# A change to a kernel

A Trainium2 kernel in raw Bass. Each change is traced through the code before it is run; then its result is given, and at the end why.

## The inputs

The reference program's inputs, by name, type and shape:

~~~text
x: float32 [64, 64, 128]
ctx_1024: float32 [64, 64, 128]
g_xattn: float32 [2]
g_ffn: float32 [2]
L0_xattn_Wq: float32 [128, 128]
L0_xattn_Wk: float32 [128, 128]
L0_xattn_Wv: float32 [128, 128]
L0_xattn_Wo: float32 [128, 128]
L0_ffn_ln1_w: float32 [2, 128]
L0_ffn_ln1_b: float32 [2, 128]
L0_ffn_ln2_w: float32 [2, 128]
L0_ffn_ln2_b: float32 [2, 128]
L0_ffn_wq: float32 [2, 128, 128]
L0_ffn_wk: float32 [2, 128, 128]
L0_ffn_wv: float32 [2, 128, 128]
L0_ffn_wo: float32 [2, 128, 128]
L0_ffn_bq: float32 [2, 128]
L0_ffn_bk: float32 [2, 128]
L0_ffn_bv: float32 [2, 128]
L0_ffn_bo: float32 [2, 128]
L0_ffn_gate_w: float32 [2, 128, 8]
L0_ffn_gate_b: float32 [2, 8]
L0_ffn_e_w1: float32 [2, 8, 128, 512]
L0_ffn_e_b1: float32 [2, 8, 512]
L0_ffn_e_w2: float32 [2, 8, 512, 128]
L0_ffn_e_b2: float32 [2, 8, 128]
L1_xattn_Wi_w: float32 [8, 384]
L1_xattn_Wi_b: float32 [8]
L1_xattn_Wf_w: float32 [8, 384]
L1_xattn_Wf_b: float32 [8]
L1_xattn_gn_w: float32 [128]
L1_xattn_gn_b: float32 [128]
L1_ffn_weight_int8: int8 [128, 128]
L1_ffn_weight_scale: float32 [128, 1]
L1_ffn_bias: float32 [128]
~~~

## The kernel

This version passes the check below. Parts that the changes do not touch are left out, as marked.

~~~python
from contextlib import ExitStack
import concourse.bass as bass
from concourse import mybir
P = 128
NSEQ, SEQ, D = 64, 64, 128
TOK = NSEQ * SEQ
NT = TOK // P
SPT = P // SEQ
HEADS, HD = 16, 8
MH, MHD = 8, 16
NE, DFF = 8, 512
CH = DFF // P
BLK = 512
NB = TOK // BLK
SUB = BLK // P
LAYERS = 2
# ... lines 17 to 41 left out
GROUP = 2
NGROUP = NT // GROUP
LAND = 3
LEAD = GROUP + LAND
AHEAD = GROUP + 5
RING = 8
ACT_GROUPS = 4
HALF = NT // 2
# ... lines 50 to 95 left out
def straight(steps, hooks=(), n=NT):
    hooks = dict(hooks)
    for i in range(n + max(step[0] for step in steps)):
        if i in hooks:
            hooks[i]()
        for step in steps:
            t = i - step[0]
            if 0 <= t < n:
                step[1](t, t % 2, *(t % buffers for buffers in step[2:]))
# ... lines 105 to 141 left out
def build(nc, A, out):
    with ExitStack() as ctx:
# ... lines 144 to 151 left out
        x_res = sb("x_res", [P, NT * D])
        inner_all = sb("inner_all", [P, TOK + QN])
        h_all = sb("h_all", [P, TOK + QN])
        inner, h_t = inner_all[:, 0:TOK], h_all[:, 0:TOK]
# ... lines 156 to 158 left out
        wx = sb("wx", [P, 4, D])
        V_END = VBUFS * SPT * HEADS * (HD + 1)
        W_END = V_END + LAYERS * 4 * D
# ... lines 162 to 166 left out
        wself = shared[:, V_END:W_END].rearrange("p (l k d) -> p l k d", l=LAYERS, k=4)
# ... lines 168 to 182 left out
        tg = sb("tg", [P, 4])
# ... lines 184 to 187 left out
        ones_row = sb("ones_row", [1, P])
# ... lines 189 to 200 left out
        before = sb("before", [NSEQ, NSEQ])
# ... lines 202 to 225 left out
        obias = sb("obias", [P, LAYERS, D])
# ... lines 227 to 254 left out
        yts = sb("yts", [P, 2, P])
# ... lines 256 to 304 left out
        csum = sb("csum", [P, NT, MH])
# ... lines 306 to 327 left out
        ps_o = psum("ps_o", 512)
        ps_xa = psum("ps_xa", 1024)
        ps_x, ps_a = ps_xa[:, 0:512], ps_xa[:, 512:1024]
        ps_v = psum("ps_v", 512)
# ... lines 332 to 348 left out
        S = {n: sem(n) for n in names.split()}
# ... lines 350 to 361 left out
        CROSS, SELF0, PRE0, SELF1, PRE1, MLSTM = (k * NT for k in range(6))
# ... lines 363 to 372 left out
        CHUNK = NT // NCHUNK
# ... lines 374 to 428 left out
        def _(sp):
# ... lines 430 to 481 left out
            sp.wait_ge(S["xn_ready"], PRE0 + NT)
# ... lines 483 to 495 left out
            def fill_rhs(g):
                sp.dma_start(rhs_all[0:ROWS_IN, g * HALF:(g + 1) * HALF, :],
                             rhs_const[0:ROWS_IN, :, :].rearrange("p h n -> p (h n)").unsqueeze(1)
                             .to_broadcast([ROWS_IN, HALF, MH * SEQ])).then_inc(filled[g], 16)
            def fill_lhs(g):
                sp.dma_start(lhs_all[0:ROWS_IN, g * HALF * P:(g + 1) * HALF * P].rearrange("p (t c) -> p t c", c=P),
                             lhs_const[0:ROWS_IN, :].unsqueeze(1).to_broadcast([ROWS_IN, HALF, P])).then_inc(filled[g], 16)
# ... lines 503 to 522 left out
        def _(pool):
# ... lines 524 to 537 left out
            def head_mask(buf, hh, hd, width, rows_):
                for part_no in range(P // rows_):
                    part = buf[part_no * rows_:(part_no + 1) * rows_, :, :]
# ... lines 541 to 549 left out
            def routing_constants():
# ... lines 551 to 553 left out
                for half in range(2):
                    part = causal[half * 64:(half + 1) * 64, :, :]
                    select(part, [[0, 8], [-1, SEQ]], 0, 1, ALU.is_ge, NEG)
                fresh(pool.memset(causal_o[:, :, :], 0.0))
                for r in range(ROWGROUPS):
                    part = causal_o[r * 32:(r + 1) * 32, :, :]
                    select(part, [[0, KM_HEADS], [-1, SEQ]], 32 * ((r + 1) % 2), 1, ALU.is_ge, NEG)
# ... lines 561 to 577 left out
            def other_constants():
# ... lines 579 to 587 left out
                for s_ in range(SPT):
                    part = lhs_const[:, s_ * SEQ:(s_ + 1) * SEQ]
                    select(part, [[-1, SEQ]], 0, 1, ALU.not_equal, 1.0)
                    for j in range(TERMS):
                        select(part, [[0, SEQ]], -(ROW_M + SPT * j + s_), 1, ALU.not_equal, -1.0)
# ... lines 593 to 604 left out
                fresh(pool.iota(dump_col[:, :], pattern=[[0, NQUAD], [SEQ, QUAD]], base=TOK, channel_multiplier=0,
                                allow_small_or_imprecise_dtypes=True))
                fresh(pool.iota(col_off[:, :], pattern=[[0, NQUAD], [-SEQ, QUAD]], base=-TOK, channel_multiplier=SEQ,
                                allow_small_or_imprecise_dtypes=True))
                fresh(pool.memset(inner_all[:, TOK:TOK + QN], 0.0))
                fresh(pool.memset(h_all[:, TOK:TOK + QN], 0.0))
                CONSTS.append(n[0])
            def kbd_step(base):
                def fn(t, par):
                    pool.wait_ge(S["qk_ready"], base + t + 1)
                    for g in range(SPT):
                        i = pool.tensor_tensor(km[:, par, g, :, :],
                                               kts[:, par, g:g + 1, :].to_broadcast([P, KM_HEADS, SEQ]),
# ... lines 618 to 620 left out
            def inner_step(t, par):
                at = tile(inner, t)
                pool.tensor_tensor(at, tile(x_res, t), rstd[:, bass.ds(t, 1)].to_broadcast([P, D]), ALU.mult
# ... lines 624 to 626 left out
                pool.tensor_tensor(at, at, nbias[:, bass.ds(t, 1)].to_broadcast([P, D]), ALU.add
                                   ).then_inc(S["inner_ready"], 1)
                pool.wait_ge(S["inner_ready"], t + 1)
                pool.sem_inc(S["scores_begun"], 1)
                pool.tensor_tensor(at, at, obias[:, 0, :], ALU.add).then_inc(S["bias_added"], 1)
            def normalise(t, par):
                pool.wait_ge(S["rstd_ready"], CH_SELF1 + t // GROUP + 1)
# ... lines 634 to 645 stand in the diff
            def gather(t):
                seen(pool, S["turn_tr"], t + 1 - XBUFS)
                pool.indirect_dma_start(xg[:, t % XBUFS, :], None, x_d,
                                        bass.IndirectOffsetOnAxis(row_from[:, t:t + 1], 0)
                                        ).then_inc(xg_loaded[t % XBUFS], 16)
            def fetch(t, par):
# ... lines 652 to 661 left out
            pool.tensor_copy(slot_of[:, :, :], slot[:, :, :]).then_inc(S["slots_cast"], 1)
            pool.wait_ge(S["rows_known"], 1)
            pool.wait_ge(S["xa_stored"], 16)
            for t in range(NTURN):
                gather(t)
# ... lines 667 to 673 stand in the diff
                pool.tensor_copy(w2s[:, par, :].unsqueeze(1), w2[:, bass.ds(e, 1), :, :].rearrange("p e c d -> p e (c d)")
                                 ).then_inc(S["w2s_ready"], 1)
            pool.wait_ge(S["ffn_w_loaded"], 16 * 4)
            pool.wait_ge(S["tables_ready"], 1)
            def quad_rows(t, par):
                seen(pool, S["quad_hid"], t - 1)
                for g in range(QUAD):
                    q = pool.value_load(col_of[0:1, bass.ds(QUAD * t + g, 1)], min_val=0, max_val=TOK + QN - SEQ)
                    i = pool.tensor_copy(hs[:, par, g * SEQ:(g + 1) * SEQ], h_all[:, bass.ds(q, SEQ)])
                i.then_inc(S["hs_ready"], 1)
            pool.wait_ge(S["pre_sb"], 2 * NB)
            pipeline(pool, [(0, quad_rows), (1, second_weights)], NQUAD, 2)
            def operands(t, par, slot):
# ... lines 687 to 689 left out
                pool.tensor_tensor(km16[:, par, :, 2:4, :],
                                   h_t[:, bass.ds(t * P, P)].rearrange("p (s k) -> p s k", s=SPT).unsqueeze(2)
                                   .to_broadcast([P, SPT, 2, SEQ]),
                                   kmask4[:, 2:4, :].unsqueeze(1).to_broadcast([P, SPT, 2, SEQ]), ALU.mult)
# ... lines 694 to 703 left out
            x3 = x_res[:, :].rearrange("p (t d) -> p t d", d=D)
            pool.wait_ge(S["x_updated"], UPD["m"] + NCH)
            for q in range(NCH):
                pool.wait_ge(S["nbias_ready"], 3 + NCHUNK)
                pool.wait_ge(S["xn_ready"], NORM1 + (q + 1) * CHT)
                pool.tensor_tensor(x3[:, q * CHT:(q + 1) * CHT, :], x3[:, q * CHT:(q + 1) * CHT, :],
                                   rowb[:, R_B1:R_B1 + D].unsqueeze(1).to_broadcast([P, CHT, D]), ALU.add
                                   ).then_inc(S["biased"], 1)
            pool.wait_ge(S["biased"], NCH)
            def finish(t, par):
                pool.wait_ge(S["o1_ready"], t + 1)
                pool.tensor_tensor(x_res[:, bass.ds(t * QW, QW)], o1[:, par, :], x_res[:, bass.ds(t * QW, QW)], ALU.add
# ... lines 716 to 718 left out
        def _(act):
# ... lines 720 to 726 left out
            copied(wx[:, :, :].rearrange("p a d -> p (a d)"), ps_s[:, 0:4 * D])
            copied(rowb[:, 512:532], ps_v[:, 0:20])
            act.wait_ge(S["setup_copied"], 2)
            nc.scalar.activation(tg[:, :], rowb[:, R_G:R_G + 4], ACT.Tanh).then_inc(S["setup_copied"], 1)
            nc.scalar.preload_act_table_set("natural_log_exp_and_others")
            def take_over(t):
                seat = ps_a[:, 2 * P:4 * P]
                moves = {8: [(vec_t[:, :], seat[:, 0:78]), (wg_t[:, :, :], seat[:, 80:112].rearrange("p (a d) -> p a d", a=2)),
                             (w8t[:, :], seat[:, P:2 * P])],
                         9: [(rowb[:, 0:256], seat)], 10: [(rowb[:, 256:512], seat)],
                         11: [(obias[:, :, :].rearrange("p l d -> p (l d)"), seat)]}
                for dst, src in moves.get(t, ()):
                    nc.scalar.copy(dst, src).then_inc(S["setup_copied"], 1)
            def evac_t(base, l, vk, both):
                def fn(t, par):
                    act.wait_ge(S["xt_ready"], TB[base] + t + 1)
                    seen(act, S["v_proj"], ATT[base] + t)
                    if vk is None:
                        i = nc.scalar.copy(xcts[:, par, :, :].rearrange("p a k -> p (a k)"), ps_x[:, 0:2 * P])
                    else:
                        i = nc.scalar.activation(xts[:, par, :], ps_x[:, 0:P], ACT.Identity,
                                                 bias=vec(vk + 1, l), scale=vec(vk, l))
# ... lines 749 to 777 left out
            def exp_step(base):
                def fn(t, par):
                    act.wait_ge(S["shifted_ready"], ATT[base] + t + 1)
                    for half in range(2):
                        part = slice(512 * half, 512 * half + 512)
# ... lines 783 to 785 left out
            def evac_pt(base, half):
                def fn(t, par):
                    act.wait_ge(S["pt_ready"], 2 * ATT[base] + 2 * t + 1 + half)
                    nc.scalar.copy(probs_t[:, par, 512 * half:512 * half + 512], ps_v[:, :]).then_inc(S["pts_ready"], 1)
                return fn
            def evac_yt(base):
                def fn(t, par):
                    act.wait_ge(S["yt_ready"], ATT[base] + t + 1)
                    nc.scalar.copy(yts[:, par, :], ps_o[:, 2 * P:3 * P]).then_inc(S["yts_ready"], 1)
# ... lines 795 to 799 left out
            def pre_affine(g):
                act.wait_ge(S["pre_tr"], g + 1)
                seen(act, S["logits_ps"], g - 1)
                nc.scalar.activation(hx[:, g % 2, :], (ps_x, ps_a)[g % 2][:, :], ACT.Identity, bias=vec(3, 0),
                                     scale=vec(2, 0)).then_inc(S["pre_sb"], 1)
            def seq_affine(g):
                act.wait_ge(S["pre_tr"], NB + g + 1)
                nc.scalar.activation(h_t[:, g * BLK:(g + 1) * BLK], (ps_x, ps_a)[g % 2][:, :], ACT.Identity,
                                     bias=vec(3, 1), scale=vec(2, 1)).then_inc(S["pre_sb"], 1)
            def turn_affine(t, par):
                act.wait_ge(S["turn_tr"], t + 1)
                nc.scalar.activation(txs[:, par, :], (ps_x, ps_a)[par][:, 0:TURN], ACT.Identity, bias=vec(3, 0),
                                     scale=vec(2, 0)).then_inc(S["turn_x"], 1)
# ... lines 813 to 830 left out
            def route_exp(l, nr, nt):
# ... lines 832 to 835 left out
                nc.scalar.activation(e21[0:nr, 0:nt], e21[0:nr, 0:nt], ACT.Exp).then_inc(S["route_exp"], 1)
# ... lines 837 to 844 left out
            def act_onehots(n):
# ... lines 846 to 851 left out
                for a, j in enumerate(cols):
                    t = q + STRIDE * j
                    nc.scalar.activation(apart[:, n % 2, a, :], turn_col[:, :], ACT.Abs, bias=slot_half[:, c, t:t + 1],
                                         scale=-1.0).then_inc(S["apart_ready"], 1)
                act.wait_ge(S["apart_ready"], ACT_COLS * (n + 1))
                for a, j in enumerate(cols):
                    t = q + STRIDE * j
                    i = nc.scalar.activation(onehot_a[:, n % 2, j, :], apart[:, n % 2, a, :], ACT.Relu,
                                             bias=row_no[:, t:t + 1], scale=minus_row[:, t:t + 1])
# ... lines 861 to 870 left out
            straight([(0, group_root)] + attention(1, 1))
            def context_copy(g):
                act.wait_ge(S["cg_tr"], g + 1)
                nc.scalar.copy(ctx_t[:, g * BLK:(g + 1) * BLK], (ps_v, ps_o)[g % 2][:, :]).then_inc(S["cg_sb"], 1)
# ... lines 875 to 901 left out
            def m_norm(g):
                for t in range(g * SUB, (g + 1) * SUB):
                    nc.scalar.activation(tile(work, t), tile(x_res, t), ACT.Identity, bias=nbias[:, t:t + 1],
                                         scale=rstd[:, t:t + 1]).then_inc(S["xn_ready"], 1)
# ... lines 906 to 912 left out
            def softplus(g):
                part = gtmp[:, g * HALF:(g + 1) * HALF, :]
                act.wait_ge(S["gate_link"], g + 1)
                nc.scalar.activation(part, part, ACT.Exp).then_inc(S["gexp_ready"], 1)
                act.wait_ge(S["gexp_ready"], g + 1)
                nc.scalar.activation(part, part, ACT.Ln, bias=1.0).then_inc(S["gln_ready"], 1)
# ... lines 919 to 928 left out
            softplus(1)
            def queries(t, par):
                seen(act, S["scores_ready"], ATT["m"] + t - 1)
                for h in range(2):
                    i = nc.scalar.activation(km16[:, par, :, h, :], h_t[:, bass.ds(t * P, P)].rearrange("p (s k) -> p s k", s=SPT),
# ... lines 934 to 943 stand in the diff
            def copy_col(t, par):
                act.wait_ge(S["o_ready"], ATT["m"] + t + 1)
# ... lines 946 to 951 stand in the diff
                nc.scalar.activation(squares[:, par, :], tile(h_t, t), ACT.Square).then_inc(S["square_ready"], 1)
            pipeline(act, [(4, copy_col), (1, decay_exp), (5, square), (0, queries)])
            act.wait_ge(S["gve_ready"], 1)
            inverse_root(gtmp[:, :, :], lsig[:, :, :], lsig[:, :, :], scale=1.0 / MHD).then_inc(S["gstd_ready"], 1)
            for q in range(NCHUNK):
# ... lines 957 to 960 left out
                for t in range(a, b):
                    nc.scalar.activation(tile(inner, t), tile(x_res, t), ACT.Identity, bias=nbias[:, t:t + 1],
                                         scale=rstd[:, t:t + 1]).then_inc(S["xn_ready"], 1)
# ... lines 964 to 974 left out
        def _(pe):
            pe.wait_ge(S["pool_const"], CONSTS[0])
            pe.wait_ge(S["weights_loaded"], 16 * len(first_loads))
            def mm(o, a, b, start=True, stop=True):
                return nc.tensor.matmul(o, a, b, start=start, stop=stop, skip_group_check=True)
# ... lines 980 to 982 left out
            mm(ps_v[:, 0:20], ones_row[:, :], rows[:, 512:532]).then_inc(S["setup_t"], 1)
            pe.wait_ge(S["setup_copied"], 2)
            def keep_streaming(n):
                for _ in range(n):
                    mm(ps_s[:, 0:512], identb[:, :], causal[:, :, :].rearrange("p a b -> p (a b)"))
            def setup_piece(t):
                seat = ps_a[:, 2 * P:4 * P]
                if t == 8:
                    pe.wait_ge(S["dve_setup"], 2)
                    nc.tensor.transpose(seat[:, 0:78], vecs[:, :], ident[0:78, 0:78])
                    mm(seat[:, 80:96], wg_raw[:, 0, :], ident[0:16, 0:16])
                    mm(seat[:, 96:112], wg_raw[:, 1, :], ident[0:16, 0:16], True, False)
                    mm(seat[:, 96:112], wg_raw[:, 2, :], ident[0:16, 0:16], False, True)
                    nc.tensor.transpose(seat[:, P:2 * P], w8f[:, :], ident[:, :])
                elif t in (9, 10):
                    mm(seat, ones_row[:, :], rows[:, (t - 9) * 256:(t - 8) * 256])
                elif t == 11:
                    for l in range(LAYERS):
                        mm(seat[:, l * D:(l + 1) * D], vec(6, l).to_broadcast([P, P]), wself[:, l, 3, :], True, False)
                        mm(seat[:, l * D:(l + 1) * D], ones_row[:, :], rows[:, R_BO + l * D:R_BO + (l + 1) * D],
# ... lines 1003 to 1009 left out
            def transposes(base, nbase):
                def fn(t, par):
                    seen(pe, S["vbd_ready"], ATT[base] + t - 1)
                    pe.wait_ge(S["xn_ready"], nbase + t + 1)
                    nc.tensor.transpose(ps_x[:, 0:P], xn[:, par, :], ident[:, :]).then_inc(S["xt_ready"], 1)
                return fn
            def project(base, l):
                w = (lambda k: wx[:, k, :]) if l is None else (lambda k: wself[:, l, k, :])
                def fn(t, par):
                    pe.wait_ge(S["xts_ready"], TB[base] + t + 1)
                    if l is None and isinstance(t, int):
                        setup_piece(t)
                    mm(ps_a[:, P:2 * P], w(1), xts[:, par, :] if l is not None else cts[:, par, :])
                    mm(ps_a[:, 0:P], w(0), xts[:, par, :]).then_inc(S["proj_ready"], 1)
                return fn
            def project_v(base, l):
                w = (lambda k: wx[:, k, :]) if l is None else (lambda k: wself[:, l, k, :])
                def fn(t, par):
                    src = xts[:, par, :] if l is not None else cts[:, par, :]
                    wv = w(2).rearrange("p (j g d) -> p g j d", g=2, d=HD)
                    for s in range(SPT):
                        for g in range(2):
                            at = 2 * P + s * SEQ
                            i = mm(ps_x[64 * g:64 * g + 64, at:at + SEQ].rearrange("p (j d) -> p j d", d=HD),
# ... lines 1034 to 1036 left out
            def scores(base, masked):
                def fn(t, par):
# ... lines 1039 to 1041 left out
                    for half in range(2 if masked else 0):
                        for s in range(SPT):
                            for r in range(ROWGROUPS):
                                rows_, c = slice(32 * r, 32 * r + 32), 32 + 32 * r - 32 * half
                                mm(ps_h[64 * s:64 * s + 64, r, 0:KM_HEADS * SEQ], ident_pad[rows_, c:c + SEQ],
                                   (causal[rows_, 0:KM_HEADS, :] if half == r % 2 else causal_o[rows_, :, :])
                                   .rearrange("p a b -> p (a b)"), half == 0, False)
                    for s in range(SPT):
                        for r in range(ROWGROUPS):
                            rows_ = slice(32 * r, 32 * r + 32)
                            i = mm(ps_h[64 * s:64 * s + 64, r, 0:KM_HEADS * SEQ], qts[rows_, par, s * SEQ:(s + 1) * SEQ],
# ... lines 1053 to 1055 left out
            def transpose_probs(base, half):
                def fn(t, par):
                    pe.wait_ge(S["probs_ready"], 2 * ATT[base] + 2 * t + 1 + half)
                    seen(pe, S["pts_ready"], 2 * ATT[base] + 2 * t + half)
                    for q in range(HEADS // 4):
                        j = HEADS // 4 * half + q
                        i = nc.tensor.transpose(ps_v[:, q * P:(q + 1) * P], probs[:, par, j * P:(j + 1) * P], ident[:, :])
                    i.then_inc(S["pt_ready"], 1)
                return fn
            def weigh(base):
                def fn(t, par, slot):
                    seen(pe, S["x_updated"], UPD[base] + t)
                    for j in range(HEADS // 2):
                        if j == HEADS // 4:
                            pe.wait_ge(S["pts_ready"], 2 * ATT[base] + 2 * t + 2)
                        for s in range(SPT):
                            i = mm(ps_o[64 * s:64 * s + 64, j * 2 * (HD + 1):(j + 1) * 2 * (HD + 1)],
# ... lines 1073 to 1075 left out
                return fn
            def transpose_y(base):
                def fn(t, par):
                    pe.wait_ge(S["y_ready"], ATT[base] + t + 1)
                    nc.tensor.transpose(ps_o[:, 2 * P:3 * P], y[:, par, :], ident[:, :]).then_inc(S["yt_ready"], 1)
                return fn
# ... lines 1082 to 1088 stand in the diff
                return [(L_SCORES, scores(base, l is not None)),
                        (L_OUT, transpose_y(base)), (L_WEIGH, transpose_probs(base, 0)), (2, project(base, l)),
                        (1, ctx_transpose(base)) if l is None else None, (1, transposes(base, nbase)),
                        (L_OUT, out_project(base, l)), (L_WEIGH, transpose_probs(base, 1)), (2, project_v(base, l)),
                        (L_WEIGH, weigh(base), VBUFS)]
            def pre_transpose(g):
                pe.wait_ge(S["xn_ready"], PRE0 + (g + 1) * SUB)
                seen(pe, S["pre_sb"], g - 1)
                for q in range(SUB):
                    i = nc.tensor.transpose((ps_x, ps_a)[g % 2][:, q * P:(q + 1) * P], tile(h_t, g * SUB + q), ident[:, :])
                i.then_inc(S["pre_tr"], 1)
            def seq_transpose(g):
                pe.wait_ge(S["xn_ready"], PRE1 + (g + 1) * SUB)
                seen(pe, S["pre_sb"], NB + g - 1)
                for q in range(SUB):
# ... lines 1104 to 1106 left out
            def pre_logits(g):
                pe.wait_ge(S["pre_sb"], g + 1)
                for q in range(SUB):
                    t = (g * SUB + q) % HALF
                    i = mm((ps_o, ps_v)[2 * g // NB][:, t * NE:(t + 1) * NE + PAD], hx[:, g % 2, q * P:(q + 1) * P], gate_wide[:, :], False, True)
                i.then_inc(S["logits_ps"], 1)
            def ranks():
                pe.wait_ge(S["mask_ready"], 3)
                row_total = rank[:, :, NT - 1]
                mm(ps_a[:, 0:NE], lower[:, :], row_total)
                mm(ps_x[:, 0:NE], ones_b[:, :], row_total).then_inc(S["rank_ps"], 1)
            def invert(k):
                pe.wait_ge(S["onehots_ready"], k + 1)
                pe.wait_ge(S["act_onehots"], k + 1)
                for j in range(COLS):
                    i = mm(ps_v[:, 0:NTURN], onehot_b[:, k % 4, j, :], onehot_a[:, k % 2, j, :],
# ... lines 1123 to 1127 left out
            def turn_hidden(t, par):
                pe.wait_ge(S["turn_x"], t + 1)
                pe.wait_ge(S["turn_w1"], t + 1)
                for c in range(CH):
                    i = mm((ps_s, ps_t)[par][:, c * TURN:(c + 1) * TURN], tw1s[:, par, c * P:(c + 1) * P], txs[:, par, :])
                i.then_inc(S["turn_hid"], 1)
            def turn_second(t, par, slot_):
                pe.wait_ge(S["turn_gelu"], t + 1)
                if isinstance(t, int):
                    pe.wait_ge(S["turn_w2"], t + 1)
                    seen(pe, S["turn_y"], t - 1)
                for c in range(CH):
                    i = mm((ps_o, ps_v)[par][:, 0:D], gels[:, par, c * TURN:(c + 1) * TURN],
# ... lines 1141 to 1145 left out
            for bank in (ps_o, ps_v):
                mm(bank[:, 0:wide * NE].rearrange("p (t e) -> p t e", e=NE), ones_row[:, :],
                   rows[:, R_GB0:R_GB0 + NE].unsqueeze(1).to_broadcast([1, wide, NE]), True, False)
# ... lines 1149 to 1162 left out
            pipeline(pe, [step for step in attention(1, 1, SELF1) if step])
            def context_group(g):
                pe.wait_ge(ctx_loaded[g // (NB // 2)], 8 * NT + 16)
                seen(pe, S["cg_sb"], g - 1)
                for q in range(SUB):
# ... lines 1168 to 1186 left out
            mm(ps_a[0:NSEQ, 0:NE], hmean[:, :], gatew[:, 1, :]).then_inc(S["seqlog_ready"], 1)
            pe.wait_ge(S["route_link"], ROUTE_COUNTS)
            mm(ps_a[0:NSEQ, 0:NE], before[:, :], counts[:, :])
            mm(ps_a[:, NE:2 * NE], ones_seq[:, :], counts[:, :]).then_inc(S["place_ps"], 1)
# ... lines 1191 to 1193 left out
            pe.wait_ge(S["place_link"], 1)
            mm(ps_x[:, 2 * PLACES:2 * PLACES + NSEQ], b2w[:, :], cw_t[:, :]).then_inc(S["place_ps"], 1)
            pe.wait_ge(S["place_link"], PLACE_TABLES)
# ... lines 1197 to 1201 left out
            def quad_hidden(t, par):
                pe.wait_ge(S["hs_ready"], t + 1)
# ... lines 1204 to 1207 left out
            def quad_second(t, par):
# ... lines 1209 to 1211 left out
                for c in range(CH):
                    i = mm((ps_o, ps_v)[par][:, 0:QN], w2s[:, par, c * D:(c + 1) * D], gels[:, par, c * QN:(c + 1) * QN],
# ... lines 1214 to 1219 left out
            for g in range(2):
                mm(ps_t[:, 512 * g:512 * g + wide * 16].rearrange("p (t n) -> p t n", n=16), ones_row[:, :],
                   rows[:, R_GI:R_GI + 16].unsqueeze(1).to_broadcast([1, wide, 16]), True, False)
            pe.wait_ge(S["quad_added"], NQUAD)
            for b in range(NB):
                seen(pe, S["rows_added"], b - 1)
                for k in range(SUB):
                    c = (b * SUB + k) * P
                    i = nc.tensor.transpose(ps_s3[:, b % 2, k * P:(k + 1) * P], inner[:, c:c + P], ident[:, :])
                i.then_inc(S["rows_ps"], 1)
                context_gates(b)
            def x_group(g):
                if g < ACT_GROUPS:
                    pe.wait_ge(S["xn_ready"], MLSTM + (g + 1) * SUB)
                else:
                    pe.wait_ge(S["xd_ready"], (g + 1 - ACT_GROUPS) * SUB)
                seen(pe, S["xg_sb"], g - 1)
                for q in range(SUB):
# ... lines 1238 to 1240 left out
            def x_gates(g):
                pe.wait_ge(S["xg_sb"], g + 1)
                for t in range(g * SUB, (g + 1) * SUB):
# ... lines 1244 to 1249 left out
            def turn_inputs(g):
                pe.wait_ge(S["gi_ready"], g + 1)
                nc.tensor.transpose(ps_o[:, g * P:(g + 1) * P], flat(gates_i, g), ident[:, :]).then_inc(S["at_ps"], 1)
            def turn_forgets(g):
                pe.wait_ge(S["lsig_ready"], g + 1)
                nc.tensor.transpose(ps_v[:, g * P:(g + 1) * P], flat(lsig, g), ident[:, :]).then_inc(S["csum_ps"], 1)
            def turn_maxes(g):
                pe.wait_ge(S["nm_ready"], g + 1)
                nc.tensor.transpose(ps_v[:, (2 + g) * P:(3 + g) * P], nm_t[:, g, :], ident[:, :]).then_inc(S["mt_ps"], 1)
# ... lines 1259 to 1269 left out
            turn_maxes(0)
            keep_streaming(12)
            turn_forgets(1)
            def decay_step(t, par):
                if isinstance(t, int) and t in (0, 7):
                    pe.wait_ge(am_spread[t // 7], STORED[2 + t // 7] + 16 * SPREADS)
                seen(pe, S["d_ready"], t - 1)
                mm(ps_t[:, par * 512:(par + 1) * 512], lhs_all[0:ROWS_IN, bass.ds(t * P, P)],
                   rhs_all[0:ROWS_IN, bass.ds(t, 1), :].rearrange("p a n -> p (a n)")).then_inc(S["a_ready"], 1)
            def scores16(t, par):
                pe.wait_ge(S["qcopy_ready"], t + 1)
                pe.wait_ge(S["kbd_ready"], ATT["m"] + t + 1)
                seen(pe, S["ctil_ready"], t - 1)
                pe.sem_inc(S["scores_begun"], 1)
                for s in range(SPT):
                    for r in range(2):
                        h_ = slice(64 * r, 64 * r + 64)
# ... lines 1287 to 1301 stand in the diff
                        a = h * (MHD + 1)
                        i = mm((ps_o, ps_v)[par][r, a:a + VCOLS], ctil[r, par, h * SEQ:(h + 1) * SEQ], v17[r, slot, a:a + VCOLS])
                i.then_inc(S["o_ready"], 1)
            pipeline(pe, [(3, weigh16, DUPS), (0, decay_step), (1, scores16)], unroll=8)
            pe.wait_ge(S["amax_ready"], 1)
            nc.tensor.transpose(ps_a[0:1, 0:P], amax[:, :], ident[:, :]).then_inc(S["amrow_ps"], 1)
            pe.wait_ge(S["scale_ready"], 1)
            mm(ps_v[:, 0:1], ones_row[:, :], am1[:, 0:1]).then_inc(S["scale_ps"], 1)
# ... lines 1310 to 1315 left out
            def q8_product(t, par):
                pe.wait_ge(S["q8t_ready"], t + 1)
                seen(pe, S["o1_ready"], t - 1)
                for v in range(QT):
                    i = mm((ps_o, ps_v)[par][:, v * D:(v + 1) * D], q8t[:, par, v * P:(v + 1) * P], w8t[:, :])
# ... lines 1321 to 1324 left out
        def _(dve):
# ... lines 1326 to 1333 left out
            def row_means(k, need, a=0, b=NT, twice=False, done="bn_done"):
# ... lines 1335 to 1340 left out
                c = slice(a, b)
# ... lines 1342 to 1353 left out
            def row_rstd(k, a=0, b=NT, twice=False, bias=False):
                c = slice(a, b)
# ... lines 1356 to 1362 left out
            def quarter_bias(q):
                c = slice(q * CHUNK, (q + 1) * CHUNK)
# ... lines 1365 to 1367 left out
            def norm_step(src, base, tb, scale):
                def fn(t, par):
                    if isinstance(t, int):
                        seen(dve, S["xt_ready"], TB[tb] + t - 1)
                    V.tensor_scalar(xn[:, par, :], tile(src, t), mean[:, bass.ds(t, 1)], scale[:, bass.ds(t, 1)],
                                    ALU.subtract, ALU.mult).then_inc(S["xn_ready"], 1)
# ... lines 1374 to 1380 left out
            def shift_step(base):
                def fn(t, par):
                    dve.wait_ge(S["max_ready"], ATT[base] + t + 1)
                    V.tensor_tensor(shifted[:, par, :].rearrange("p (r h k) -> p r h k", r=ROWGROUPS, k=SEQ), ps_h4,
                                    rowmax[:, par, :].rearrange("p (r h) -> p r h", r=ROWGROUPS).unsqueeze(3)
                                    .to_broadcast([P, ROWGROUPS, KM_HEADS, SEQ]), ALU.subtract
                                    ).then_inc(S["shifted_ready"], 1)
                return fn
            def y_step(base):
                def fn(t, par):
                    dve.wait_ge(S["o_ready"], ATT[base] + t + 1)
                    o3_ = ps_o[:, 0:HEADS * (HD + 1)].rearrange("p (h d) -> p h d", h=HEADS)
                    V.reciprocal(recip[:, par, :].unsqueeze(2), o3_[:, :, HD:HD + 1]).then_inc(S["recip_ready"], 1)
                    dve.wait_ge(S["recip_ready"], ATT[base] + t + 1)
                    V.tensor_tensor(y[:, par, :].rearrange("p (h d) -> p h d", h=HEADS), o3_[:, :, 0:HD],
                                    recip[:, par, :].unsqueeze(2).to_broadcast([P, HEADS, HD]), ALU.mult
                                    ).then_inc(S["y_ready"], 1)
                return fn
# ... lines 1399 to 1406 stand in the diff
            def attention(base, src, dst, nbase, norm, scale):
                return [(L_OUT + 1, sums_step(dst, "x_updated", UPD[base])), (L_OUT, y_step(base)),
                        (L_SCORES, max_step(base)), (0, norm_step(src, nbase, base, norm)),
                        (L_OUT, add_step(base, dst, scale)), (L_SCORES, shift_step(base))]
            def first_choices():
                k = [0]
# ... lines 1413 to 1416 left out
                for h in range(2):
                    t_ = slice(h * HALF, (h + 1) * HALF)
                    scored = (ps_o, ps_v)[h][:, 0:HALF * NE].rearrange("p (t e) -> p t e", e=NE)
                    def wide(v):
                        return v[:, t_].unsqueeze(2).to_broadcast([P, HALF, NE])
# ... lines 1422 to 1446 left out
            def best_two():
# ... lines 1448 to 1452 left out
                r = slice(0, NSEQ)
                lg, c1, c2 = logits[r, 0:1, :], cw[r, 0:1, :], oneh[r, 0:1, :]
                def wide(v):
                    return v[r, 0:1].unsqueeze(2).to_broadcast([NSEQ, 1, NE])
# ... lines 1457 to 1477 left out
            def pre_norm(g):
                for t in range(g * SUB, (g + 1) * SUB):
                    V.tensor_scalar(tile(h_t, t), tile(inner, t), mean[:, t:t + 1], rstd[:, t:t + 1],
                                    ALU.subtract, ALU.mult).then_inc(S["xn_ready"], 1)
            def seq_norm(g):
                if g >= 2:
                    dve.wait_ge(S["pre_tr"], NB + g - 1)
                for q in range(SUB):
                    t = g * SUB + q
                    V.tensor_scalar(xw[:, g % 2, q * P:(q + 1) * P], tile(inner, t), mean[:, t:t + 1], rstd[:, t:t + 1],
                                    ALU.subtract, ALU.mult).then_inc(S["xn_ready"], 1)
# ... lines 1489 to 1493 left out
            def find_slots():
# ... lines 1495 to 1538 left out
                V.tensor_scalar(row_from[:, :], ps_v[:, 0:NTURN], float(HALF_ROW), None, ALU.add).then_inc(S["rows_known"], 1)
# ... lines 1540 to 1562 left out
            def x_sums(a, b):
                for q in range(4):
                    part = range(max(a, q * (NT // 4)), min(b, (q + 1) * (NT // 4)))
# ... lines 1566 to 1572 left out
            V.tensor_scalar(coef[:, 0:1], tg[:, 0:1], ROW0_PAIRS, None, ALU.mult).then_inc(S["dve_setup"], 1)
# ... lines 1574 to 1580 left out
            chained(dve, [attention("x", x_res, x_res, CROSS, rstd, coef[:, 0:1]),
                          attention(0, x_res, inner, SELF0, rstd_twice, 1.0)],
# ... lines 1583 to 1596 left out
            V.tensor_scalar(rowb[:, 0:2 * D], rowb[:, 0:2 * D], tg[:, 1:2], None, ALU.mult).then_inc(S["dve_setup"], 1)
            V.tensor_scalar(rowb[:, 2 * D:4 * D], rowb[:, 2 * D:4 * D], tg[:, 3:4], None, ALU.mult
# ... lines 1599 to 1608 left out
            def fetched_stats(t, par):
                dve.wait_ge(S["second_done"], t + 1)
                V.bn_stats(stats[:, t, :], tile(inner, t)).then_inc(S["row_done"], 1)
                dve.wait_ge(S["row_done"], t + 1)
                V.bn_aggr(aggr[:, t, :], stats[:, t, :]).then_inc(S["stats_done"], 1)
            sums_, y_, max_, _, add_, shift_ = attention(1, inner, inner, SELF1, rstd, 1.0)
            straight([(LAND, combine_first)] + later([y_, max_], LEAD) + [(LAND, combine_second), (LAND, fetched_stats)]
                     + later([sums_, add_, shift_], LEAD))
# ... lines 1617 to 1629 left out
            def make_tables():
                k = [0]
                def link(i):
                    k[0] += 1
                    i.then_inc(S["place_link"], 1)
                    dve.wait_ge(S["place_link"], k[0])
                dve.wait_ge(S["place_ps"], 2)
                link(V.tensor_copy(cw_t[:, :], ps_o[0:NE, 0:NSEQ]))
# ... lines 1638 to 1645 left out
                link(V.tensor_tensor(chosen_place[:, :, :], chosen[:, :, :],
                                     place_base[:, :].unsqueeze(1).to_broadcast([NSEQ, 2, NE]), ALU.mult))
# ... lines 1648 to 1650 left out
                                         ALU.is_equal, ALU.mult))
                    link(V.scalar_tensor_tensor(at_place[:, 1, c, :], place_no[:, :], place[:, c:c + 1], col_off[:, :],
                                                ALU.is_equal, ALU.mult))
                assert k[0] == PLACE_TABLES
                link(V.tensor_tensor(past[:, :, :], pair_no[:, :, :],
# ... lines 1656 to 1671 stand in the diff
                                   ps_x[:, 2 * PLACES:2 * PLACES + NSEQ].unsqueeze(2).to_broadcast([P, NSEQ, SEQ])))
                dve.wait_ge(S["tables_ready"], 1)
            make_tables()
            def add_quad(t, par):
                q = [dve.value_load(col_of[0:1, bass.ds(QUAD * t + g, 1)], min_val=0, max_val=TOK + QN - SEQ)
                     for g in range(QUAD)]
                dve.wait_ge(S["quad_out"], t + 1)
                seen(dve, S["quad_added"], t)
                for g in range(QUAD):
                    i = V.scalar_tensor_tensor(inner_all[:, bass.ds(q[g], SEQ)], (ps_o, ps_v)[par][:, g * SEQ:(g + 1) * SEQ],
# ... lines 1682 to 1686 left out
            def add_rows(b):
                dve.wait_ge(S["rows_ps"], b + 1)
                c = slice(b * BLK, (b + 1) * BLK)
                V.scalar_tensor_tensor(x_res[:, c], ps_s3[:, b % 2, :], tg[:, 2:3], x_res[:, c], ALU.mult, ALU.add
                                       ).then_inc(S["rows_added"], 1)
            def block_sums(b):
                dve.wait_ge(S["rows_added"], b + 1)
                for t in range(b * SUB, (b + 1) * SUB):
                    V.bn_stats(stats[:, t, :], tile(x_res, t)).then_inc(S["bn_done"], 1)
            def m_norm(g):
                for t in range(g * SUB, (g + 1) * SUB):
                    V.tensor_scalar(tile(work, t), tile(x_res, t), mean[:, t:t + 1], rstd[:, t:t + 1],
                                    ALU.subtract, ALU.mult).then_inc(S["xd_ready"], 1)
            def m_bias(g):
                if g < ACT_GROUPS:
                    dve.wait_ge(S["xn_ready"], MLSTM + (g + 1) * SUB)
                else:
                    dve.wait_ge(S["xd_ready"], (g + 1 - ACT_GROUPS) * SUB)
                xg3 = x_res[:, g * BLK:(g + 1) * BLK].rearrange("p (t d) -> p t d", d=D)
                V.tensor_tensor(xg3, xg3, rowb[:, R_GNB:R_GNB + D].unsqueeze(1).to_broadcast([P, SUB, D]), ALU.add
# ... lines 1707 to 1731 left out
            def gates_in(g):
                t_ = slice(g * HALF, (g + 1) * HALF)
# ... lines 1734 to 1740 left out
            def log_gates(g):
                t_ = slice(g * HALF, (g + 1) * HALF)
# ... lines 1743 to 1745 left out
            def running(g):
                dve.wait_ge(S["csum_ps"], g + 1)
                gate_step(V.tensor_tensor_scan(cs_t, again[:, 0, :], ps_v[:, g * P:(g + 1) * P], 0.0, ALU.mult, ALU.add))
# ... lines 1749 to 1788 left out
                V.tensor_reduce(head_sum[:, par, :], o[:, :, 0:MHD], AXX, ALU.add).then_inc(S["sum_ready"], 1)
# ... lines 1790 to 1799 left out
            def head_norms():
# ... lines 1801 to 1811 left out
                dve.wait_ge(S["emd_ready"], 1)
# ... lines 1813 to 1820 left out
                def apply(q):
                    part = gtmp[:, q * CHUNK:(q + 1) * CHUNK, :].rearrange("p t h -> p (t h)")
# ... lines 1823 to 1844 left out
            def largest(q):
                dve.wait_ge(S["xn_ready"], NORM1 + (q + 1) * CHT)
# ... lines 1847 to 1859 left out
            V.reciprocal(xscale[:, 1:2], ps_v[:, 0:1]).then_inc(S["fin_link"], 1)
            V.tensor_copy(xscale[:, 0:1], ps_v[:, 0:1]).then_inc(S["fin_link"], 1)
# ... lines 1862 to 1897 left out
~~~

## The check

Each version is built for the chip and then run in the instruction-level simulator with its race detector on. The run must end, and the outputs must be finite and agree with the reference within bounds. A version can fail by a data race, a semaphore race, a deadlock, NaN or inf, wrong values, a read of memory that it has not written, or a refusal by the build. The simulator fills memory that was never written with NaN and refuses most reads of bytes that still belong to an earlier tile. The race detector takes semaphore waits and drains, with what follows from them, as order. Queue order serves between TensorE's matmuls and transposes, except in the row-tile case below; on another engine it does not order a compute instruction's write after an earlier compute instruction's read, whatever the distance. It also counts as data races, when nothing orders them, two engines on one PSUM bank and 32-partition quadrant, reads included; two matmuls from different row tiles of one tiling mode into one bank and quadrant; and two Pool instructions in which different Q7 cores both read or both write the same 16 partitions, the cores being counted from each operand's start partition. A wait on an engine's compute instruction covers its earlier compute instructions. Most reads of SBUF or PSUM bytes last written under another tensor's name are refused, padding included.

## Change 1, to the kernel above

~~~diff
--- before.py
+++ after.py
@@ -634,12 +634,6 @@
                 seen(pool, S["xt_ready"], TB[1] + t - 1)
                 pool.tensor_scalar(xn[:, par, :], tile(inner, t), aggr[:, t, 0:1], rstd[:, t:t + 1],
                                    ALU.subtract, ALU.mult).then_inc(S["xn_ready"], 1)
-            def four_biases(t, par):
-                if t % SUB == SUB - 1:
-                    pool.wait_ge(S["xn_ready"], SELF1 + t + 1)
-                    part = inner[:, (t + 1 - SUB) * D:(t + 1) * D].rearrange("p (a d) -> p a d", d=D)
-                    pool.tensor_tensor(part, part, obias[:, 1:2, :].to_broadcast([P, SUB, D]), ALU.add
-                                       ).then_inc(S["bias_added"], SUB)
             def kbd_after_scores(t, par):
                 pool.wait_ge(S["scores_ready"], ATT[1] + t)
                 kbd_step(ATT[1])(t, par)
@@ -667,7 +661,7 @@
             pool.wait_ge(S["turn_out"], NTURN)
             for b in range(XBUFS):
                 pool.wait_ge(y_stored[b], 16 * len(range(b, NTURN, XBUFS)))
-            straight([(LEAD, normalise), (AHEAD, kbd_after_scores), (AHEAD - 1, four_biases), (0, fetch)])
+            straight([(LEAD, normalise), (AHEAD, kbd_after_scores), (0, fetch)])
             def second_weights(t, par):
                 seen(pool, S["quad_out"], t - 1)
                 e = pool.value_load(expert_of[0:1, bass.ds(t, 1)], min_val=0, max_val=NE - 1)
@@ -934,10 +928,6 @@
                                              ACT.Copy, scale=kmask4[:, h, 0:1])
                 i.then_inc(S["kbd_ready"], 1)
             def decay_exp(t, par):
-                if isinstance(t, int) and t == 1:
-                    act.wait_ge(S["mt_ps"], 2)
-                    nc.scalar.activation(csum[:, :, :].rearrange("p t h -> p (t h)"), ps_v[:, 2 * P:4 * P], ACT.Exp, scale=-1.0
-                                         ).then_inc(S["emd_ready"], 1)
                 act.wait_ge(S["a_ready"], t + 1)
                 seen(act, S["ctil_ready"], t - 1)
                 nc.scalar.activation(probs[:, par, 0:512], ps_t[:, par * 512:(par + 1) * 512], ACT.Exp).then_inc(S["d_ready"], 1)
@@ -946,6 +936,10 @@
                 o = (ps_o, ps_v)[par][:, 0:MH * (MHD + 1)].rearrange("p (h d) -> p h d", h=MH)
                 nc.scalar.copy(norm_col[:, bass.ds(t, 1), :].rearrange("p a h -> p (a h)").unsqueeze(2), o[:, :, MHD:MHD + 1]
                                ).then_inc(S["col_ready"], 1)
+                if isinstance(t, int) and t == 1:
+                    act.wait_ge(S["mt_ps"], 2)
+                    nc.scalar.activation(csum[:, :, :].rearrange("p t h -> p (t h)"), ps_v[:, 2 * P:4 * P], ACT.Exp, scale=-1.0
+                                         ).then_inc(S["emd_ready"], 1)
             def square(t, par):
                 act.wait_ge(S["cent_ready"], t + 1)
                 seen(act, S["sqsum_ready"], t - 1)
@@ -1082,7 +1076,9 @@
             def out_project(base, l):
                 def fn(t, par):
                     pe.wait_ge(S["yts_ready"], ATT[base] + t + 1)
-                    mm(ps_o[:, 3 * P:4 * P], yts[:, par, :], wx[:, 3, :] if l is None else wself[:, l, 3, :]
+                    if l == 1:
+                        mm(ps_o[:, 3 * P:4 * P], ones_row[:, :], obias[0:1, l, :], True, False)
+                    mm(ps_o[:, 3 * P:4 * P], yts[:, par, :], wx[:, 3, :] if l is None else wself[:, l, 3, :], l != 1, True
                        ).then_inc(S["outp_ready"], 1)
                 return fn
             def attention(base, l, nbase):
@@ -1287,15 +1283,15 @@
                         i = mm((ps_s3, ps_xa3)[par][64 * s:64 * s + 64, r, 0:4 * SEQ], qts[h_, par, s * SEQ:(s + 1) * SEQ],
                                km16[h_, par, s, :, :].rearrange("p h k -> p (h k)"))
                 i.then_inc(S["scores_ready"], 1)
-                if isinstance(t, int) and t == 0:
-                    turn_maxes(1)
             def weigh16(t, par, slot):
-                if isinstance(t, int) and t == 1:
+                if isinstance(t, int) and t == 3:
                     pe.wait_ge(S["emd_ready"], 1)
                 pe.wait_ge(S["ctil_ready"], t + 1)
                 pe.wait_ge(S["vb16_ready"], t + 1)
                 seen(pe, S["cent_ready"], t - 1)
                 pe.sem_inc(S["scores_begun"], 1)
+                if isinstance(t, int) and t == 1:
+                    turn_maxes(1)
                 for h in range(MH):
                     for s in range(SPT):
                         r = slice(64 * s, 64 * s + 64)
@@ -1399,8 +1395,8 @@
             def add_step(base, dst, scale):
                 def fn(t, par):
                     dve.wait_ge(S["outp_ready"], ATT[base] + t + 1)
-                    if base != "x":
-                        dve.wait_ge(S["bias_added"], base * NT + t + 1)
+                    if base == 0:
+                        dve.wait_ge(S["bias_added"], t + 1)
                     V.scalar_tensor_tensor(tile(dst, t), ps_o[:, 3 * P:4 * P], scale, tile(dst, t), ALU.mult, ALU.add
                                            ).then_inc(S["x_updated"], 1)
                 return fn
@@ -1656,16 +1652,20 @@
                                      upto_b[0:1, NE:2 * NE].unsqueeze(1).to_broadcast([1, NQUAD, NE]), ALU.is_ge))
                 link(V.tensor_reduce(expert_f[:, :], past[:, :, 0:NE - 1], AXX, ALU.add))
                 link(V.tensor_copy(expert_of[:, :], expert_f[:, :]))
+                quarter = TOK // 4
+                def residual(q):
+                    c = slice(q * quarter, (q + 1) * quarter)
+                    V.scalar_tensor_tensor(x_res[:, c], inner[:, c], tg[:, 2:3], x_res[:, c], ALU.mult, ALU.add
+                                           ).then_inc(S["place_link"], 1)
+                    k[0] += 1
+                residual(0)
                 dve.wait_ge(S["place_ps"], 4)
                 link(V.tensor_copy(place_w[:, :], ps_x[:, 0:PLACES]))
                 V.tensor_tensor(col_of[:, :], ps_x[0:1, PLACES:2 * PLACES], dump_col[:, :], ALU.add
                                 ).then_inc(S["tables_ready"], 1)
-                quarter = TOK // 4
-                for q in range(4):
-                    c = slice(q * quarter, (q + 1) * quarter)
-                    V.scalar_tensor_tensor(x_res[:, c], inner[:, c], tg[:, 2:3], x_res[:, c], ALU.mult, ALU.add
-                                           ).then_inc(S["place_link"], 1)
-                k[0] += 4
+                dve.wait_ge(S["hs_ready"], 2)
+                for q in range(1, 4):
+                    residual(q)
                 dve.wait_ge(S["place_link"], k[0])
                 dve.wait_ge(S["place_ps"], 3)
                 link(V.tensor_copy(inner[:, :].rearrange("p (q i) -> p q i", i=SEQ),
~~~

### Trace

1. The hunks, in order.
- Pool: `four_biases` goes. It read `xn_ready`, wrote `inner` four tiles at a time, read `obias[:, 1:2, :]` and added `SUB` to `bias_added`.
- Pool: the `straight` list loses step `AHEAD - 1`.
- ACT `decay_exp`: the t == 1 block (wait `mt_ps` 2, Exp from `ps_v[:, 2P:4P]` into `csum`, inc `emd_ready`) leaves.
- ACT `copy_col`: the same block arrives after the copy that increments `col_ready`.
- PE `out_project`: for l == 1 an extra K = 1 matmul puts `obias[0:1, 1, :]` into `ps_o[:, 3P:4P]`, and the main matmul accumulates.
- PE `scores16`/`weigh16`: `turn_maxes(1)` moves from scores t = 0 to weigh t = 1, and the `emd_ready` wait moves from t = 1 to t = 3.
- DVE `add_step`: `bias_added` is awaited only for base 0.
- DVE `make_tables`: `residual(0)` moves before the `place_ps` 4 wait, and quarters 1 to 3 follow a wait for `hs_ready` 2.

2. Bias arithmetic. Before, `inner` received obias and then `1.0 * outproj`. Now it receives `1.0 * (outproj + obias)`, since base 1 has scale `1.0`. The new operands are `ones_row` [1, 128] and `obias[0:1, 1, :]` [1, 128], both SBUF, both on partition 0, output [128, 128] fp32 in 512 bytes of one bank. `ones_row` against `rows` is already a matmul pair, and `obias` is allocated without a dtype, as `ones_row` is. The operands are legal. The values agree up to rounding.

3. Accumulation flags. The start matmul clears the bits of the whole bank `ps_o` but no data. Could that break an open group? `transpose_y` and the `weigh` outputs are finished at that point, and the next matmul is the partner with start False, onto bits just set. For base "x" and 0, `l != 1` gives start True as before. The step closes on `l != 1, True`.

4. Who wrote `obias`? ACT `take_over(11)` copies it from the seat. The new matmul follows `pe.wait_ge(S["yts_ready"], ATT[base] + t + 1)`, an increment from a much later ACT instruction, and such a wait covers earlier ones. `ones_row` precedes through `pool_const`. The write of `ps_o[:, 3P:4P]` comes after `y_ready` for t, and DVE issues `y_step(t)` after `add_step(t-1)`. Closed.

5. Ordering lost with `bias_added`. Can DVE write `inner` tile t while Pool `normalise(t)` reads it? PE `transposes` waits `xn_ready` for SELF1 + t + 1, and `outp_ready` follows that through `xts_ready`, the scores and `yts_ready`. Pool's read is therefore ordered before `add_step`. Base 0 counts: `inner_step` adds one per tile, so `t + 1` is the old `0 * NT + t + 1`. Closed.

6. DVE tables. Can `dve.wait_ge(S["hs_ready"], 2)` deadlock? `tables_ready` is incremented by the `col_of` instruction just before. Pool then runs `quad_rows(0)`, and in the next trip `quad_rows(1)` ahead of `second_weights(0)`. The `quad_hid` need for t = 1 is t - 1 = 0. `pre_sb` 2*NB belongs to earlier transposes. Pool thus reaches 2 without the residuals.

7. `place_link` counts: `residual(0)` adds one and `k[0] += 1`. The following link waits for k including it. The three later residuals bring k to the same total as before, then `dve.wait_ge(S["place_link"], k[0])` precedes the overwrite of `inner`. The PE threshold `PLACE_TABLES` is passed before any of this. The printed lines close the step.

8. Are the t == 1 and t == 3 cases still Python integers? PE's `decay_step` tests t = 7 with unroll 8, so trips 0 to 7 are unrolled there, and `weigh16(3)` is in trip 6. ACT `copy_col(1)` is in trip 5 with largest offset 5. PE, with largest offset 3, has trips up to 7 unrolled, which suggests rounding up to the unroll; trip 5 would then be unrolled. The `pipeline` body is left out.

9. `turn_maxes(1)` at `weigh16(1)`. It waits `nm_ready` 2, writes `ps_v[:, 3P:4P]` and increments `mt_ps` to 2. The weigh matmuls then write `ps_v` from column 0, the last head starting at 119. The data of columns 256 to 511 survive, because start clears only bits. ACT waits `o_ready` for t = 1, so PE is finished with the bank. PE next writes `ps_v` at `weigh16(3)`, after `emd_ready`. PE against ACT is ordered.

10. DVE against ACT on `ps_v`. For t = 1, par = 1, so `o` is `ps_v`. `copy_col(1)` waits only for `o_ready`, copies, and increments `col_ready`. DVE also reads `o` there: `V.tensor_reduce(head_sum[:, par, :], o[:, :, 0:MHD], ...)`. The copy and that read are on one bank and all quadrants, reads included. The ACT side has no wait on DVE, so in the passing version the order has to run from the copy to DVE, most directly through a `col_ready` wait. The DVE wait lines themselves are left out.

11. Before, the Exp was in `decay_exp(1)`, ACT trip 2, and `weigh16(1)` waited `emd_ready` before filling `ps_v`. Every DVE read of tile 1 came after it through `o_ready`. Now trip 5 runs: copy (`col_ready` 2), `mt_ps` 2 already met, then Exp of `ps_v[:, 2P:4P]`, 256 columns. After `col_ready` 2 DVE may start the reduce in columns 0 to 135 of the same bank. Nothing printed holds it for the Exp: the printed DVE wait `dve.wait_ge(S["emd_ready"], 1)` is in `head_norms`, after the loop.

12. Could another wait cover the Exp? `decay_exp(4)` follows it in trip 5 and gives `d_ready` 5. If DVE waited for that before reducing tile 1, the order would hold. That needs the DVE step that makes `ctil` for t = 4 to precede the sums of t = 1. `weigh16(3)` needs `cent_ready` 2, which does not force it, and ACT and PE both put the deepest step first. The DVE list is left out, so this stays possible but less likely. The Trainium skill's PSUM page says that a ScalarE read with a VectorE read on one bank and quadrant collides even at disjoint columns, and that the bank × quadrant is what semaphores must guard.

13. Weighing. The bias matmul, the lost Pool waits and the residual order close on printed lines. The moved Exp loses the `emd_ready` guard that kept it ahead of all DVE reads of `ps_v` for tile 1, and now sits after the increment that most likely releases DVE into that bank. The forecast is a PSUM bank race between ACT's Exp and DVE's reads of `ps_v` for tile 1. The left-out DVE steps are the main doubt.

Verdict before the run: it fails with a data race (chance of passing: 30 in 100).

### Result

The version failed with a data race.

~~~text
PsumBankConflict: PSUM bank conflict (core 0): DVE READ(ps_v) and the earlier Activation READ(ps_v) both use PSUM bank 7, partitions 0-31, and nothing orders them: the earlier instruction is Activation instruction #1727 and engine DVE is only synchronized with Activation instructions through #1726.
Prior Instruction I-4367 : ACT Activation wait:S[mt_ps]>=2 out=[dt.float32@csum_set:[[256, 128], [1, 256]]] in=[dt.float32@ps_v_set+256:[[512, 128], [1, 256]], 0, -1, 0] func=ActivationFunctionType.Exp  update:S[emd_ready]++1
Current Instruction I-12867 : DVE TensorReduce wait:S[col_ready]>=2 out=[dt.float32@head_sum_set+8:[[16, 128], [1, 8]]] in=[dt.float32@ps_v_set:[[512, 128], [17, 8], [1, 16]]] op=AluOpType.add axis=AxisListType.X  update:S[sum_ready]++1
Prior Instruction Traceback:
  File
~~~

## Trying a fix

Steps 11 and 12: `Activation instruction #1727` is the Exp; `wait:S[col_ready]>=2` on `I-12867` covers only the copy, through `#1726`. The repair can place the Exp inside that count. Running it before the copy does so and keeps the later `emd_ready` wait.

~~~diff
--- before.py
+++ after.py
@@ -935,10 +935,10 @@
                 act.wait_ge(S["o_ready"], ATT["m"] + t + 1)
                 o = (ps_o, ps_v)[par][:, 0:MH * (MHD + 1)].rearrange("p (h d) -> p h d", h=MH)
-                nc.scalar.copy(norm_col[:, bass.ds(t, 1), :].rearrange("p a h -> p (a h)").unsqueeze(2), o[:, :, MHD:MHD + 1]
-                               ).then_inc(S["col_ready"], 1)
                 if isinstance(t, int) and t == 1:
                     act.wait_ge(S["mt_ps"], 2)
                     nc.scalar.activation(csum[:, :, :].rearrange("p t h -> p (t h)"), ps_v[:, 2 * P:4 * P], ACT.Exp, scale=-1.0
                                          ).then_inc(S["emd_ready"], 1)
+                nc.scalar.copy(norm_col[:, bass.ds(t, 1), :].rearrange("p a h -> p (a h)").unsqueeze(2), o[:, :, MHD:MHD + 1]
+                               ).then_inc(S["col_ready"], 1)
             def square(t, par):
                 act.wait_ge(S["cent_ready"], t + 1)
~~~

The copy's `col_ready` increment now follows the Exp, so the reduce that waits for 2 is ordered after both reads of `ps_v`. No count changes. `mt_ps` 2 is given before `o_ready` for t = 1 in `weigh16(1)`, so no new cycle arises, and `weigh16(3)` still waits for `emd_ready`. The remaining risk is a fault in later parts, such as the residual order, that the stopped run never reached; the trace closed those on printed lines. Chance of passing: 89 in 100.

The patched version passed the check.

The run confirms that the patched version passes the check, though it was not run on a chip. The patch cures the fault and keeps every part of the change. For tile 1 alone, the copy and its `col_ready` increment now come after the Exp. The forecast calls the residual order something "that the stopped run never reached". That is false: DVE issues `make_tables()` before the reported reduce.

## Why change 1 failed

The deciding rule is the check's: two engines on one PSUM bank and quadrant need order between them, reads included. Before the change, PE's `weigh16(1)` waited for `emd_ready` before it filled `ps_v`, and `o_ready` carried that order on. The same wait at t == 3 protects only the later PE writes.

A chip can be harmed. The PSUM page of the Trainium skill says that a ScalarE read and a VectorE read overlapping in time on one bank and quadrant raise `PSUM_COLLISION`, disjoint columns included, and that colliding readers mostly get wrong data. Whether the two overlap in this kernel was not run.

The trace in hindsight. The forecast was right, and step 11 decided it. Step 10 inferred the `col_ready` wait while DVE's wait lines were left out; the message prints it. Step 12's doubt, that `d_ready` might order the Exp first, is settled by the message too. Step 8 guessed the unrolling from a left-out `pipeline` body; the Exp's presence in the message settles it for ACT's t == 1. The patched version keeps every other change of the diff, so the bias matmul, the residual order and the Pool step raised no objection in the simulator. One statement in step 12 is false: ACT does not put its deepest step first. Its list is `[(4, copy_col), (1, decay_exp), (5, square), (0, queries)]`, so `square` at offset 5 comes third; PE's list does start with its deepest step. The forecast did not depend on it.

To carry over. When a PSUM read is moved behind an instruction whose semaphore releases another engine into the same bank and quadrant, check that a wait, this one or another, still orders the moved read against that engine's accesses, even if both only read and their columns are disjoint.
